# A change to a kernel

A Trainium2 kernel in raw Bass. Each change is traced through the code before it is run; then its result is given, and at the end why.

## The inputs

From the reference program:

~~~python
kernel_name = 'mk_hybrid_d1_jaxref_r8_64b8ea'
~~~

The reference program's inputs, by name, type and shape:

~~~text
L0_attn_a_embeddings: float32 [8, 512, 128]
L0_attn_a_W_Q: float32 [128, 128]
L0_attn_a_W_K: float32 [128, 128]
L0_attn_a_W_V: float32 [128, 128]
L0_attn_b_ln1_w: float32 [128]
L0_attn_b_ln1_b: float32 [128]
L0_attn_b_ln2_w: float32 [128]
L0_attn_b_ln2_b: float32 [128]
L0_attn_b_att_tmk: float32 [1, 1, 128]
L0_attn_b_att_tmv: float32 [1, 1, 128]
L0_attn_b_att_tmr: float32 [1, 1, 128]
L0_attn_b_time_decay: float32 [128]
L0_attn_b_time_first: float32 [128]
L0_attn_b_Wk: float32 [128, 128]
L0_attn_b_Wv: float32 [128, 128]
L0_attn_b_Wr: float32 [128, 128]
L0_attn_b_Wo: float32 [128, 128]
L0_attn_b_ffn_tmk: float32 [1, 1, 128]
L0_attn_b_ffn_tmr: float32 [1, 1, 128]
L0_attn_b_Wkey: float32 [512, 128]
L0_attn_b_Wrec: float32 [128, 128]
L0_attn_b_Wval: float32 [128, 512]
L0_ffn_Wg: float32 [128, 32]
L0_ffn_W1: float32 [32, 128, 64]
L0_ffn_W2: float32 [32, 64, 128]
L0_ffn_W3: float32 [32, 128, 64]
L0_ffn_Ws1: float32 [128, 128]
L0_ffn_Ws2: float32 [128, 128]
L0_ffn_Ws3: float32 [128, 128]
~~~

## The kernel

This version passes the check below. Parts that the changes do not touch are left out, as marked.

~~~python
from contextlib import ExitStack
from typing import NamedTuple
import concourse.bass as bass
from concourse import mybir
ALU = mybir.AluOpType
ACT = mybir.ActivationFunctionType
AX_X = mybir.AxisListType.X
F32 = mybir.dt.float32
F32R = mybir.dt.float32r
BF16 = mybir.dt.bfloat16
P = 128
B = 8
S = 512
D = 128
T = S // P
E = 32
H = 64
TOP_K = 4
CAPACITY = 4 * (B * S * TOP_K) // E
PAIRS = E * H // P
UNITS = PAIRS + 1
GROUPS = 4
GP = PAIRS // GROUPS
GRING = 2
# ... lines 25 to 30 stand in the diff
LOW_ON_POOL = ((4, 6, 7, 8, 11, 12, 14, 15), (4, 6, 8, 12, 14), (6, 10, 14), (6, 10, 11, 14), (0, 6, 8, 12, 14), (0, 3, 6, 7, 9, 12, 15), (0, 1, 4, 8, 14))
HIDDEN = 5
# ... lines 33 to 39 left out
FB = 4
EPS = 1e-5
SCALE = 1.0 / float(D) ** 0.5
MASKED = -1.0e30
NEVER = -1.0e38
BASE = 1
LN1_W, LN1_B, LN2_W, LN2_B, MIX_K, MIX_V, MIX_R, DECAY, FIRST, FMIX_K, FMIX_R = range(11)
M_K, M_V, M_R, M_O, M_REC, M_S1, M_S3, M_S2, M_VAL = 0, 1, 2, 3, 4, 5, 6, 7, 8
N_MATS = 12
class Plan(NamedTuple):
    g: int | None = None
    att: int | None = None
    begin: int | None = None
    finish: int | None = None
    out: int | None = None
    cmix: int | None = None
    pro: int | None = None
    mode: int = 0
def begun(g):
    return sum(1 for at in BEGIN_AT if at < g)
# ... lines 60 to 64 left out
def hybrid_kernel(nc, x_in, att_mats, mats, key_in, vecs, w_gate, w1_in, w3_in, w2_in, x_out):
    with ExitStack() as ctx:
# ... lines 67 to 70 left out
        def sem(name):
            return ctx.enter_context(nc.semaphore(name))
# ... lines 73 to 76 left out
        mt = sb("mt", [P, N_MATS, D])
        vec = sb("vec", [P, 11])
        wg = sb("wg", [P, E])
        w1h = sb("w1h", [P, UNITS, P], F32R)
        w1l = sb("w1l", [P, UNITS, P], F32R)
        w3h = sb("w3h", [P, UNITS, P], F32R)
        w3l = sb("w3l", [P, UNITS, P], F32R)
        key_h = sb("key_h", [P, FB * P], F32R)
        key_l = sb("key_l", [P, FB * P], F32R)
        w2h = sb("w2h", [P, UNITS, P], F32R)
        w2l = sb("w2l", [P, UNITS, P], F32R)
        w2f = sb("w2f", [P, len(NATIVE_UNITS), P])
        qk_m = sb("qk_m", [P, D])
        ident = sb("ident", [P, P])
        ident_b = sb("ident_b", [P, P], BF16)
        causal_b = sb("causal_b", [P, P], BF16)
# ... lines 93 to 98 left out
        a_ve = sb("a_ve", [P, T])
        a_rs = sb("a_rs", [P, T])
        a_xn = sb("a_xn", [P, T, D])
        a_xT = sb("a_xT", [P, 1 + S])
        a_g = sb("a_g", [P, S])
        a_v = sb("a_v", [P, T, D])
        a_p = sb("a_p", [P, S])
        a_pT = sb("a_pT", [P, S])
        a_mx = sb("a_mx", [P, T])
# ... lines 108 to 127 left out
        r_wT = sb("r_wT", [E, S])
        m_xh = sb("m_xh", [P, 2, S], F32R)
        m_xl = sb("m_xl", [P, 2, S], F32R)
        m_wb = sb("m_wb", [P, GRING * GP, S])
        w_stage = m_wb[:, :, :].rearrange("p a (b c) -> p (a b) c", c=P)
        m_th = sb("m_th", [P, 2, S])
        m_v = sb("m_v", [P, 2, S])
        m_h = sb("m_h", [P, HIDDEN, S])
# ... lines 136 to 141 stand in the diff
        t_xv = sb("t_xv", [P, S])
        t_xr = sb("t_xr", [P, S])
        t_k = sb("t_k", [P, S])
# ... lines 145 to 159 left out
        w2_stage = f_kk[:, :, :].rearrange("p a (b c) -> p (a b) c", c=P)
        f_hn, f_h, f_d, f_xk, f_xr = a_xn, a_xT, a_g, a_p, a_pT
# ... lines 162 to 168 stand in the diff
        pa = [bank("pa0"), bank("pa1")]
        pb = [bank("pb0"), bank("pb1")]
        py = bank("py")
        pq = bank("pq")
        pu, pv = bank("pu"), bank("pv")
        u_scratch = nc.dram_tensor("u_scratch", [KEPT, P, S], F32, kind="Internal").ap()
        w_scratch = nc.dram_tensor("w_scratch", [2 * B, GROUPS, GP, 2, S], F32, kind="Internal").ap()
        names = (
            "in_x0 in_x1 in_xr in_am in_vec in_wg in_w1 in_w3 in_w2 in_mt in_key "
            "c_pool c_dve c_dec0 c_dec c_qkm_ps c_qkm "
# ... lines 179 to 185 stand in the diff
            "f_stats f_mvs f_ve f_rstd f_nm f_hn f_tr f_h f_d f_xk f_xh f_xl f_key f_rk f_kk f_rec f_zero f_tr2 f_kv f_g f_x "
# ... lines 187 to 193 stand in the diff
                eng.wait_ge(sig[name], value)
        def done(n):
            return n + BASE
        block = ctx.enter_context(nc.Block())
        xv = x_in.rearrange("b (t p) d -> b p t d", p=P)
        ov = x_out.rearrange("b (t p) d -> b p t d", p=P)
        def layer_of(q):
            return (0 if q < B else 1) if isinstance(q, int) else (0 if q.max_val < B else 1)
# ... lines 202 to 221 left out
        def wait_weighted(eng, g, p):
# ... lines 223 to 230 stand in the diff
            return p in TANH_UNITS[is_late(g)]
# ... lines 232 to 251 left out
        def split_low(eng, g, p, signal):
            at = halves_at(g, p)
            eng.wait_ge(sig["m_hh"], split_units.index(UNITS * g + p) + 1)
            eng.tensor_tensor(m_hl[:, at, :], hidden(g, p), m_hh[:, at, :].bitcast(F32), ALU.subtract)\
# ... lines 256 to 261 stand in the diff
            if m < KEPT:
# ... lines 263 to 268 left out
        def _(sp):
# ... lines 270 to 275 left out
            for i, p in enumerate(NATIVE_UNITS):
                sp.dma_start(w2f[:, i, :], w2_in[:, p, :]).then_inc(sig["in_w2f"], 16)
            sp.dma_start(mt[:, :, :], mats).then_inc(sig["in_mt"], 16)
            sp.dma_start(key_stage, key_in).then_inc(sig["in_key"], 16)
            for c in range(2, B):
                sp.dma_start(chunk(c), xv[c]).then_inc(sig["in_xr"], 16)
            for name in ("m_v", "m_h", "m_y", "m_x"):
                sp.sem_inc(sig[name], BASE)
            def keep(it):
                if it.cmix is not None and it.cmix < KEPT:
                    sp.wait_ge(sig["u_out"], 16 * it.cmix + 16)
                    if it.cmix > 0:
                        sp.wait_ge(sig["f_x"], 2 * it.cmix)
                    sp.dma_start(wide(t_u2[:, :, :]), u_scratch[it.cmix]).then_inc(sig["u_in"], 16)
# ... lines 290 to 292 left out
            def spread_weights(q):
                sp.wait_ge(sig["r_wT"], q + 1)
                sp.dma_start(w_scratch[q].rearrange("j a h s -> (j a h) s"), r_wT[:, :]).then_inc(sig["w_out"], 16)
                sp.wait_ge(sig["w_out"], 16 * q + 16)
                for j in range(GROUPS):
# ... lines 298 to 314 stand in the diff
                                     w_scratch[q, j, :, h, :].partition_broadcast(H)).then_inc(wb_in[j], 16)
            def store(c):
                sp.wait_ge(sig["m_x"], done(B + c + 1))
# ... lines 318 to 328 left out
        def _(pool):
            pool.memset(ident[:, :], 0.0).then_inc(sig["c_pool"], 1)
            pool.memset(ident_b[:, :], 0.0).then_inc(sig["c_pool"], 1)
            pool.memset(causal_b[:, :], 0.0).then_inc(sig["c_pool"], 1)
# ... lines 333 to 339 stand in the diff
            pool.affine_select(out=causal_b[:, :], in_=causal_b[:, :], compare_op=ALU.is_ge, fill=MASKED, base=0,
# ... lines 341 to 346 stand in the diff
            def unit(g, p):
# ... lines 348 to 369 stand in the diff
                                       ALU.subtract).then_inc(sig["m_xl"], 1)
# ... lines 371 to 386 left out
            def channel_step(m, slot, mode):
# ... lines 388 to 391 left out
                if slot == (3, 5, 5, 5)[mode]:
                    rsqrt(a_rs[:, :], a_ve[:, :], "f_ve", m + 1, "f_rstd")
# ... lines 394 to 426 stand in the diff
                split_low(pool, 2 * B - 1, UNITS - 1, "m_hl_pool")
        @block.scalar
        def _(act):
# ... lines 430 to 435 left out
            def unit(g, p, late):
# ... lines 437 to 440 left out
                if p not in TANH_UNITS[late]:
                    ins = act.activation(m_th[:, p % 2, :], pa[p % 2][:, :], ACT.Silu)
                else:
# ... lines 444 to 495 stand in the diff
                    act.wait_ge(sig["t_nm"], 2 * m + 2)
# ... lines 497 to 570 left out
            def out_copy(g):
                if g is None or (isinstance(g, int) and g == 0):
# ... lines 573 to 581 stand in the diff
                    if slot == (3, 3, 2, 3, 3, 3, 3)[it.mode]:
                        out_copy(g)
                    if it.att is not None:
                        att_step(it.att, slot, it.mode)
# ... lines 586 to 596 stand in the diff
                split_high(2 * B - 1, p)
# ... lines 598 to 604 stand in the diff
                for t in range(T):
                    ins = pe.transpose(ps[:, P * t:P * (t + 1)], src[:, t, :], ident[:, :])
# ... lines 607 to 612 stand in the diff
# ... lines 613 to 626 left out
            def out_product(g, p):
# ... lines 628 to 633 stand in the diff
                    pe.matmul(py[:, :], w2f[:, NATIVE_UNITS.index(p), :], hidden(g, p), start=False, stop=False)\
                      .then_inc(sig["m_y"], 1)
# ... lines 636 to 647 left out
            def out_turn(g, ps, q=None):
# ... lines 649 to 651 left out
                if q is not None:
                    pe.wait_ge(sig["r_wT"], q)
                for t in range(T):
# ... lines 655 to 664 stand in the diff
                        pe.wait_ge(sig["m_x"], done(n_chunk))
                    pe.matmul(pv[:, :], qk_m[:, :], a_xT[:, 0:S], start=True, stop=True).then_inc(sig["a_gps"], 1)
                    for t in range(T):
# ... lines 668 to 714 stand in the diff
                    elif begin is not None:
                        pe.wait_ge(sig["t_h"], begin + 1)
                    elif not (isinstance(q, int) and q < 2):
                        pe.wait_ge(sig["m_x"], done(q - 1))
# ... lines 719 to 731 stand in the diff
                    for t in range(T):
                        later = T - t
                        pe.matmul(pq[:, E * (t + 1):E * (T + 1)].rearrange("p (a e) -> p a e", a=later),
                                  ones_b[:, :], r_sel[:, t:t + 1, :].broadcast_to([P, later, E]),
                                  start=(t == 0), stop=False, skip_group_check=True)
# ... lines 737 to 748 stand in the diff
                    pe.wait_ge(sig["r_wT"], q)
                    wait(pe, "t_u2", m)
# ... lines 751 to 770 left out
            def channel_step(m, slot, q, mode):
# ... lines 772 to 793 left out
                if slot == (16, 16, 16, 16)[mode]:
                    pe.wait_ge(sig["f_kk"], FB * m + FB)
                    for t in range(T):
                        for j in range(FB):
                            ins = pe.matmul(pu[:, P * t:P * (t + 1)], f_kk[:, j, P * t:P * (t + 1)],
# ... lines 799 to 811 stand in the diff
                        if slot == (5, 6, 4, 7, 4, 10, 4)[it.mode]:
                            out_turn(g, out_bank(it), it.pro)
                    if it.att is not None:
                        att_step(it.att, slot, g, it.begin is not None, it.mode)
                    if it.out is not None:
                        time_out(it.out, slot, it.pro, OUTS[it.mode])
# ... lines 818 to 832 stand in the diff
# ... lines 833 to 835 left out
        def _(dve):
# ... lines 837 to 877 left out
                    dve.tensor_tensor(gated(g, p), m_th[:, r, :], pb[r][:, :], ALU.mult).then_inc(sig["m_v"], 1)
# ... lines 879 to 890 left out
            def add_out(g, ps):
# ... lines 892 to 894 left out
# ... lines 895 to 943 stand in the diff
                dve.tensor_scalar(a_nm[:, a:b], a_mx[:, a:b], -SCALE, None, ALU.mult).then_inc(sig["a_nm"], 1)
            def add_att(n, i, tiles):
                a, b = tiles[0], tiles[-1] + 1
                dve.wait_ge(sig["a_exp"], 3 * n + i + 1)
                dve.reciprocal(a_ri[:, a:b], a_sum[:, a:b]).then_inc(sig["a_ri"], 1)
# ... lines 949 to 977 stand in the diff
                    dve.reciprocal(r_ri[:, :], r_sum[:, :]).then_inc(sig["r_ri"], 1)
                    dve.wait_ge(sig["r_ri"], q + 1)
# ... lines 980 to 986 stand in the diff
# ... lines 987 to 996 left out
# ... lines 997 to 1003 stand in the diff
                                      r_carry[:, :].unsqueeze(1).broadcast_to([P, T, E]), ALU.add).then_inc(sig["r_pos"], 1)
# ... lines 1005 to 1110 left out
                                             op0=ALU.mult, op1=ALU.add).then_inc(sig["f_x"], 1)
# ... lines 1112 to 1120 stand in the diff
                        add_out(g, out_bank(it))
                    if it.att is not None:
                        att_step(it.att, slot, it.mode)
                    if it.out is not None:
                        time_out(it.out, slot, OUTS[it.mode])
                    if it.begin is not None:
                        time_begin(it.begin, slot, BEGINS[it.mode])
# ... lines 1128 to 1140 stand in the diff
            for g in range(2 * B):
# ... lines 1142 to 1153 left out
        return np.ascontiguousarray(np.stack(blocks, axis=1))
# ... lines 1155 to 1178 left out
~~~

## The check

Each version is built for the chip and then run in the instruction-level simulator with its race detector on. The run must end, and the outputs must be finite and agree with the reference within bounds. A version can fail by a data race, a semaphore race, a deadlock, NaN or inf, wrong values, a read of memory that it has not written, or a refusal by the build. The simulator fills memory that was never written with NaN and refuses most reads of bytes that still belong to an earlier tile.

## Change 1, to the kernel above

~~~diff
--- before.py
+++ after.py
@@ -25,6 +25,7 @@
 LATE = B - 2
 LAG = 4
 SPLIT_LAG = 2
+OPENING = 40
 NATIVE_UNITS = (1, 3, 5, 7, 9, 11, 13, 15)
 MODES = (0, 0, 1, 1, 1, 1, 3, 4, 3, 4, 3, 4, 2, 5, 6, 6)
 NATIVE = ((9,), (1, 3, 5, 7, 9, 11, 13, 15), (1, 3, 5, 7, 9, 11, 13, 15), (1, 3, 5, 7, 9, 15), (1, 3, 5, 7, 9, 11, 13, 15), (1,), (9, 13))
@@ -136,6 +137,7 @@
         m_hh = sb("m_hh", [P, HALVES, S], F32R)
         m_hl = sb("m_hl", [P, HALVES, S], F32R)
         m_y = sb("m_y", [P, S])
+        spread = m_y[0:E, :].rearrange("e (p m) -> e p m", p=GP)
         t_u = sb("t_u", [P, T, D])
         t_h = sb("t_h", [P, 1 + S])
         t_xk = sb("t_xk", [P, S])
@@ -162,7 +164,7 @@
         f_g = a_p[:, :]
         f_tr = wide(a_v[:, :, :])
         r_xn, r_xT = t_k[:, :].rearrange("p (t d) -> p t d", t=T), t_v
-        key_stage = t_k[:, :]
+        key_stage = t_xk[:, :]
         r_nm, t_nm, f_nm = sb("r_nm", [P, T]), sb("t_nm", [P, 2 * T]), a_nm
         t_st, t_mv = sb("t_st", [P, T, 6]), sb("t_mv", [P, T, 2])
         t_ve, t_rs = sb("t_ve", [P, 2 * T]), sb("t_rs", [P, 2 * T])
@@ -179,7 +181,7 @@
             "a_stats a_mvs a_vedone a_rstd a_xn a_tr a_xT a_gps a_vps a_g a_v a_s a_mx a_nm a_exp a_pT a_pTs a_o a_ri a_add "
             "r_stats r_mvs r_vedone r_rstd r_nm r_xn r_tr r_xT m_xh m_xl r_lgps r_mx r_lg r_ex r_sum r_ri r_p r_top r_pad r_rep "
             "r_sel r_ws r_cnt r_pos r_w r_carry r_wTps r_wT w_out "
-            "c_wh c_wl m_a m_b m_th m_u m_u_late m_v m_h m_hh "
+            "c_w c_wb c_wbs m_a m_b m_th m_u m_u_late m_v m_h m_hh "
             "m_hl_dve m_hl_pool m_y m_ys m_yT m_x in_w2f u_out u_in "
             "t_stats t_mvs t_ve t_rstd t_nm t_hn t_tr t_h t_d t_xk t_kps t_vps t_rps t_k t_v t_r t_pp t_a0 t_a1 t_qq t_b0 t_b1 "
             "t_expa t_expb t_ev t_n2 t_aa t_bb t_n1 t_d1 t_den t_num t_ri t_y t_rw t_ops t_u t_u2 "
@@ -187,7 +189,6 @@
             "out_done stats_seen"
         ).split()
         sig = {n: sem("s_" + n) for n in names}
-        wb_first = [sem(f"s_wb_first{p}") for p in range(GP)]
         wb_in = [sem(f"s_wb_in{j}") for j in range(GROUPS)]
         def wait(eng, name, value):
             if not (isinstance(value, int) and value <= 0):
@@ -223,8 +224,6 @@
             if isinstance(g, int) and g < 0:
                 return
             eng.wait_ge(sig["m_h"], done(PAIRS * g + p + 1))
-        def front(step):
-            step(Plan(att=1, pro=0), lead=5)
         def is_late(g):
             return (g if isinstance(g, int) else g.max_val) >= LATE
         def by_tanh(g, p):
@@ -256,6 +255,12 @@
                .then_inc(sig[signal], 1)
         def chunk(c):
             return x_sb[:, c, :, :]
+        def att_places(n, i):
+            if n > 0:
+                return pv, a_p, pu, a_pT, pu
+            return ((pv, a_p, pb[0], a_pT, pu), (pa[0], m_th[:, 0, :], pb[1], m_v[:, 0, :], pv),
+                    (pa[1], m_th[:, 1, :], py, m_v[:, 1, :], pb[0]))[i]
+        W_UP, W_DOWN, W_SHARED, W_KEY = 6, 9, 15, 17
         def out_bank(it):
             return pq if it.begin is None and it.cmix is None else pv
         def kept(eng, m):
@@ -298,17 +303,13 @@
                     if j >= GRING:
                         sp.wait_ge(sig["m_h"], done(PAIRS * q + GP * (j - GRING + 1)))
                     elif isinstance(q, int) and q == 0:
-                        sp.wait_ge(sig["c_wl"], 2)
+                        sp.wait_ge(sig["c_w"], W_UP)
                     else:
                         sp.wait_ge(sig["m_h"], done(PAIRS * (q - 1) + GP * (GROUPS - GRING + j + 1)))
                     if j == GRING:
                         keep(plan(q))
                     at = GP * (j % GRING)
-                    if isinstance(q, int) and q == 0 and j == 0:
-                        for p in range(GP):
-                            for h in range(2):
-                                sp.dma_start(m_wb[H * h:H * (h + 1), p, :],
-                                             w_scratch[q, j, p, h, :].partition_broadcast(H)).then_inc(wb_first[p], 16)
+                    if q == 0 and j == 0:
                         continue
                     for h in range(2):
                         sp.dma_start(m_wb[H * h:H * (h + 1), at:at + GP, :],
@@ -333,7 +334,8 @@
             pool.memset(tri_b[:, :], 1.0).then_inc(sig["c_pool"], 1)
             pool.memset(ones_b[:, :], 1.0).then_inc(sig["c_pool"], 1)
             pool.memset(minus_half[:, :], -0.5).then_inc(sig["c_pool"], 1)
-            pool.wait_ge(sig["c_pool"], 6)
+            pool.memset(spread[:, :, :], 1.0).then_inc(sig["c_pool"], 1)
+            pool.wait_ge(sig["c_pool"], 7)
             for m in (ident, ident_b):
                 pool.affine_select(out=m[:, :], in_=m[:, :], compare_op=ALU.not_equal, fill=1.0, base=0,
                                    pattern=[[-1, P]], channel_multiplier=1).then_inc(sig["c_pool"], 1)
@@ -341,6 +343,11 @@
                                pattern=[[-1, P]], channel_multiplier=1).then_inc(sig["c_pool"], 1)
             pool.affine_select(out=tri_b[:, :], in_=tri_b[:, :], compare_op=ALU.is_ge, fill=0.0, base=0,
                                pattern=[[1, P]], channel_multiplier=-1).then_inc(sig["c_pool"], 1)
+            pool.affine_select(out=spread[:, :, :], in_=spread[:, :, :], compare_op=ALU.is_ge, fill=0.0, base=0,
+                               pattern=[[P, GP], [1, P]], channel_multiplier=-H).then_inc(sig["c_pool"], 1)
+            pool.wait_ge(sig["c_pool"], 12)
+            pool.affine_select(out=spread[:, :, :], in_=spread[:, :, :], compare_op=ALU.is_ge, fill=0.0, base=H - 1,
+                               pattern=[[-P, GP], [-1, P]], channel_multiplier=H).then_inc(sig["c_pool"], 1)
             def rsqrt(out, in_, ready, n, signal):
                 pool.wait_ge(sig[ready], n)
                 pool.tensor_tensor(out, in_, minus_half[:, 0:out.shape[1]], ALU.pow).then_inc(sig[signal], 1)
@@ -348,22 +355,20 @@
                 if p == PAIRS:
                     return
                 if isinstance(g, int) and g == 0 and p < GP:
-                    pool.wait_ge(wb_first[p], 32)
+                    pool.wait_ge(sig["c_wbs"], p + 1)
                 elif p % GP == 0:
                     pool.wait_ge(wb_in[p // GP], 32 * g + 32 if p else 32 * g)
                 pool.wait_ge(sig["m_v"], done(UNITS * g + p + 1))
                 wait_hidden(pool, g, p)
                 pool.tensor_tensor(hidden(g, p), gated(g, p), m_wb[:, p % (GRING * GP), :],
                                    ALU.mult).then_inc(sig["m_h"], 1)
-            def split_weights(blocks, high, low, src, loaded):
-                pool.wait_ge(sig[loaded[0]], 16)
-                pool.wait_ge(sig["c_wh"], loaded[1])
-                pool.tensor_tensor(low[:, blocks, :], src, high[:, blocks, :].bitcast(F32),
-                                   ALU.subtract).then_inc(sig["c_wl"], 1)
+            def att_step(n, slot, mode):
+                if slot == (0, 2, 1, 22)[mode]:
+                    rsqrt(a_rs[:, :], a_ve[:, :], "a_vedone", n + 1, "a_rstd")
             def pro_step(q, slot, mode):
-                if slot == (2, 4, 0, 0, 0, 2, 0)[mode]:
+                if slot == (2, 4, 0, 0, 0, 2, 0, 22)[mode]:
                     rsqrt(r_rs[:, :], r_ve[:, :], "r_vedone", q + 1, "r_rstd")
-                if slot == (7, 6, 5, 8, 14, 14, 11)[mode]:
+                if slot == (7, 6, 5, 8, 14, 14, 11, 26)[mode]:
                     pool.wait_ge(sig["r_xT"], q + 1)
                     pool.wait_ge(sig["m_xh"], q + 1)
                     pool.tensor_tensor(m_xl[:, q % 2, :], r_xT[:, :], m_xh[:, q % 2, :].bitcast(F32),
@@ -394,33 +399,26 @@
                 if slot == (7, 6, 6, 10)[mode]:
                     pool.wait_ge(sig["f_h"], m + 1)
                     pool.tensor_tensor(f_d[:, :], f_h[:, 1:1 + S], f_h[:, 0:S], ALU.subtract).then_inc(sig["f_d"], 1)
-            def iteration(it, lead=0):
+            def iteration(it):
                 g = it.g
-                for slot in range(-lead, UNITS + 1):
+                for slot in range(UNITS + 1):
                     if g is not None and slot < UNITS:
                         unit(g, slot)
                         before = unit_before(g, slot, 1)
                         if UNITS * g + slot > 0 and not native(*before) and low_on_pool(*before):
                             split_low(pool, *before, "m_hl_pool")
-                    if it.att is not None and slot == (0, 2)[it.mode]:
-                        rsqrt(a_rs[:, :], a_ve[:, :], "a_vedone", it.att + 1, "a_rstd")
+                    if it.att is not None:
+                        att_step(it.att, slot, it.mode)
                     if it.cmix is not None:
                         channel_step(it.cmix, slot, it.mode - 2)
                     if it.begin is not None:
                         time_begin(it.begin, slot, BEGINS[it.mode])
                     if it.pro is not None:
-                        pro_step(it.pro, slot + lead, it.mode)
-            iteration(Plan(att=0))
-            split_weights(slice(0, PAIRS), w1h, w1l, w_stage[:, 0:PAIRS, :], ("in_w1", 1))
-            split_weights(slice(0, PAIRS), w3h, w3l, w_stage[:, PAIRS:2 * PAIRS, :], ("in_w3", 2))
-            split_weights(slice(0, PAIRS), w2h, w2l, w2_stage, ("in_w2", 3))
-            split_weights(slice(PAIRS, UNITS), w1h, w1l, mt[:, M_S1:M_S1 + 1, :], ("in_mt", 4))
-            split_weights(slice(PAIRS, UNITS), w3h, w3l, mt[:, M_S3:M_S3 + 1, :], ("in_mt", 5))
-            split_weights(slice(PAIRS, UNITS), w2h, w2l, mt[:, M_S2:M_S2 + 1, :], ("in_mt", 6))
-            pool.wait_ge(sig["in_key"], 16)
-            pool.wait_ge(sig["c_wh"], 7)
-            pool.tensor_tensor(key_l[:, :], key_stage, key_h[:, :].bitcast(F32), ALU.subtract).then_inc(sig["c_wl"], 1)
-            front(iteration)
+                        pro_step(it.pro, slot, it.mode)
+            for slot in range(OPENING):
+                att_step(0, slot, 2)
+                att_step(1, slot, 3)
+                pro_step(0, slot, 7)
             for g in range(2 * B):
                 iteration(plan(g))
             if low_on_pool(2 * B - 1, UNITS - 1):
@@ -444,52 +442,64 @@
                     ins = act.activation(m_th[:, p % 2, :], pa[p % 2][:, :], ACT.Tanh, scale=0.5)
                 ins.then_inc(sig["m_th"], 1)
             def att_step(n, slot, mode):
-                if slot == (3, 5)[mode]:
+                if slot == (3, 5, 4, 25)[mode]:
                     act.wait_ge(sig["a_tr"], n + 1)
+                    if n == 1:
+                        act.wait_ge(sig["a_s"], 3)
                     act.activation(a_xT[:, 0:S], pu[:, :], ACT.Copy).then_inc(sig["a_xT"], 1)
-                if slot == (4, 9)[mode]:
+                if slot == (4, 9, 6, 27)[mode]:
                     act.wait_ge(sig["a_gps"], n + 1)
                     act.activation(a_g[:, :], pv[:, :], ACT.Copy).then_inc(sig["a_g"], 1)
                     act.wait_ge(sig["a_vps"], n + 1)
                     act.activation(wide(a_v[:, :, :]), pu[:, :], ACT.Copy).then_inc(sig["a_v"], 1)
-                if slot == (8, 10)[mode]:
+                if slot == (8, 10, 9, 29)[mode]:
                     att_exp(n, 0, (0, 1), (0, P))
-                if slot == (10, 10)[mode]:
+                if slot == (10, 10, 10, 31)[mode]:
                     turn_probs(n, 0, 3)
                     att_exp(n, 1, (2,), (0,))
-                if slot == (11, 13)[mode]:
+                if slot == (11, 13, 11, 33)[mode]:
                     turn_probs(n, 1, 3)
-                if slot == (12, 13)[mode]:
+                if slot == (12, 13, 11, 34)[mode]:
                     att_exp(n, 2, (3,), (0,))
-                if slot == (15, 14)[mode]:
+                if slot == (15, 14, 12, 35)[mode]:
                     turn_probs(n, 2, 4)
             def att_exp(n, i, tiles, at):
                 act.wait_ge(sig["a_nm"], 3 * n + i + 1)
-                wait(act, "a_pT", 3 * n + i)
+                scored, prob = att_places(n, i)[:2]
+                if n > 0:
+                    act.wait_ge(sig["a_pT"], 3 * n + i)
                 for t, o in zip(tiles, at):
-                    ins = act.activation(a_p[:, o:o + P * (t + 1)], pv[:, o:o + P * (t + 1)], ACT.Exp,
+                    ins = act.activation(prob[:, o:o + P * (t + 1)], scored[:, o:o + P * (t + 1)], ACT.Exp,
                                          bias=a_nm[:, t:t + 1], scale=SCALE, accum_out=a_sum[:, t:t + 1])
                 ins.then_inc(sig["a_exp"], 1)
             def turn_probs(n, i, blocks):
                 act.wait_ge(sig["a_pT"], 3 * n + i + 1)
-                act.activation(a_pT[:, 0:P * blocks], pu[:, 0:P * blocks], ACT.Copy).then_inc(sig["a_pTs"], 1)
+                turned, dst = att_places(n, i)[2:4]
+                act.activation(dst[:, 0:P * blocks], turned[:, 0:P * blocks], ACT.Copy).then_inc(sig["a_pTs"], 1)
             def pro_step(q, slot, cmix, mode):
-                if slot == (6, 7, 6, 3, 4, 8, 4)[mode]:
+                if slot == (6, 7, 6, 3, 4, 8, 4, 24)[mode]:
                     vectors_loaded()
                     act.wait_ge(sig["r_nm"], q + 1)
                     normalise(r_xn, chunk(sequence(q)), r_rs, r_nm, "r_xn")
-                if slot == (7, 7, 6, 7, 5, 12, 5)[mode]:
+                if slot == (7, 7, 6, 7, 5, 12, 5, 26)[mode]:
                     act.wait_ge(sig["r_tr"], q + 1)
                     wait(act, "t_n2", begun(q - 1))
                     act.activation(r_xT[:, :], router_bank(cmix)[:, :], ACT.Copy).then_inc(sig["r_xT"], 1)
                     act.activation(m_xh[:, q % 2, :], router_bank(cmix)[:, :], ACT.Copy).then_inc(sig["m_xh"], 1)
-                if slot == (8, 8, 9, 11, 9, 13, 6)[mode]:
+                if slot == (8, 8, 9, 11, 9, 13, 6, 29)[mode]:
                     act.wait_ge(sig["r_lg"], q + 1)
                     act.activation(wide(r_ex[:, :, :]), wide(r_lg[:, :, :]), ACT.Exp).then_inc(sig["r_ex"], 1)
-                if slot == (13, 13, 15, 14, 13, 14, 12)[mode]:
+                if slot == (13, 13, 15, 14, 13, 14, 12, 36)[mode]:
                     act.wait_ge(sig["r_wTps"], q + 1)
                     wait(act, "w_out", 16 * q)
                     act.activation(r_wT[:, :], pq[0:E, :], ACT.Copy).then_inc(sig["r_wT"], 1)
+            def spread_step(slot):
+                if slot == (37,)[0]:
+                    for p in range(GP):
+                        act.wait_ge(sig["c_wb"], p + 1)
+                        if p == 0:
+                            act.wait_ge(sig["c_w"], W_UP)
+                        act.activation(m_wb[:, p, :], (pq, py)[p % 2][:, :], ACT.Copy).then_inc(sig["c_wbs"], 1)
             def time_begin(m, slot, q, mode):
                 if slot == (4, 4, 4)[mode]:
                     vectors_loaded()
@@ -573,9 +583,9 @@
                     return
                 act.wait_ge(sig["m_y"], done(UNITS * g))
                 act.activation(m_y[:, :], py[:, :], ACT.Copy).then_inc(sig["m_ys"], 1)
-            def iteration(it, lead=0):
+            def iteration(it):
                 g = it.g
-                for slot in range(-lead, UNITS + 1):
+                for slot in range(UNITS + 1):
                     if g is not None and slot < UNITS:
                         unit(g, slot, is_late(g))
                         split_high(*unit_before(g, slot, SPLIT_LAG))
@@ -586,11 +596,14 @@
                     if it.cmix is not None:
                         channel_step(it.cmix, slot, it.mode - 2)
                     if it.pro is not None:
-                        pro_step(it.pro, slot + lead, it.cmix, it.mode)
+                        pro_step(it.pro, slot, it.cmix, it.mode)
                     if it.begin is not None:
                         time_begin(it.begin, slot, it.pro, BEGINS[it.mode])
-            iteration(Plan(att=0))
-            front(iteration)
+            for slot in range(OPENING):
+                att_step(0, slot, 2)
+                att_step(1, slot, 3)
+                pro_step(0, slot, None, 7)
+                spread_step(slot)
             for g in range(2 * B):
                 iteration(plan(g))
             for p in range(UNITS - SPLIT_LAG, UNITS):
@@ -598,7 +611,7 @@
             out_copy(2 * B)
         @block.tensor
         def _(pe):
-            pe.wait_ge(sig["c_pool"], 10)
+            pe.wait_ge(sig["c_pool"], 13)
             pe.wait_ge(sig["in_am"], 16)
             pe.matmul(pv[:, 0:D], am[:, 0, :], am[:, 1, :], start=True, stop=True).then_inc(sig["c_qkm_ps"], 1)
             def turn(ps, src, signal):
@@ -607,6 +620,10 @@
                 ins.then_inc(sig[signal], 1)
             def unit(g, p):
                 k = UNITS * g + p
+                if k == 0:
+                    pe.wait_ge(sig["c_w"], W_UP)
+                elif g == 0 and p == PAIRS:
+                    pe.wait_ge(sig["c_w"], W_SHARED)
                 if p == 0:
                     pe.wait_ge(sig["m_xl"], g + 1)
                     pe.wait_ge(sig["m_xh"], g + 1)
@@ -628,6 +645,9 @@
                 k = UNITS * g + p
                 if p == 0:
                     wait(pe, "m_ys", g)
+                    if g == 0:
+                        pe.wait_ge(sig["c_w"], W_DOWN)
+                        pe.wait_ge(sig["c_wbs"], GP)
                 if native(g, p):
                     pe.wait_ge(sig["in_w2f"], 16 * len(NATIVE_UNITS))
                     wait_weighted(pe, g, p)
@@ -655,10 +675,12 @@
                     ins = pe.transpose(ps[:, P * t:P * (t + 1)], m_y[:, P * t:P * (t + 1)], ident[:, :])
                 ins.then_inc(sig["m_yT"], 1)
             def att_step(n, slot, n_chunk, n_chunk_in_pv, mode):
-                if slot == (3, 5)[mode]:
+                if slot == (3, 5, 2, 23)[mode]:
                     pe.wait_ge(sig["a_xn"], n + 1)
+                    if n == 1:
+                        pe.wait_ge(sig["a_add"], 3)
                     turn(pu, a_xn, "a_tr")
-                if slot == (4, 7)[mode]:
+                if slot == (4, 7, 5, 26)[mode]:
                     pe.wait_ge(sig["c_qkm"], 1)
                     pe.wait_ge(sig["a_xT"], n + 1)
                     if n_chunk is not None and n_chunk_in_pv:
@@ -668,47 +690,55 @@
                         ins = pe.matmul(pu[:, P * t:P * (t + 1)], a_xT[:, P * t:P * (t + 1)], am[:, 2, :],
                                         start=True, stop=True)
                     ins.then_inc(sig["a_vps"], 1)
-                if slot == (6, 9)[mode]:
+                if slot == (6, 9, 7, 28)[mode]:
                     pe.wait_ge(sig["a_g"], n + 1)
-                    scores(n, (0, 1), (0, P))
-                if slot == (10, 10)[mode]:
+                    scores(n, 0, (0, 1), (0, P))
+                if slot == (10, 10, 10, 31)[mode]:
+                    probs(n, 0, 3)
+                if slot == (10, 10, 8, 31)[mode]:
+                    scores(n, 1, (2,), (0,))
+                if slot == (10, 10, 11, 31)[mode]:
                     pe.wait_ge(sig["a_v"], n + 1)
-                    probs(n, 0, 3)
-                    scores(n, (2,), (0,))
                     values(n, 0, (0, 1), (0, P))
-                if slot == (11, 12)[mode]:
+                if slot == (11, 12, 11, 32)[mode]:
                     probs(n, 1, 3)
-                if slot == (11, 13)[mode]:
-                    scores(n, (3,), (0,))
-                if slot == (12, 13)[mode]:
+                if slot == (11, 13, 8, 33)[mode]:
+                    scores(n, 2, (3,), (0,))
+                if slot == (12, 13, 12, 33)[mode]:
                     values(n, 1, (2,), (0,))
-                if slot == (13, 13)[mode]:
+                if slot == (13, 13, 12, 34)[mode]:
                     probs(n, 2, 4)
-                if slot == (16, 16)[mode]:
+                if slot == (16, 16, 13, 35)[mode]:
                     values(n, 2, (3,), (0,))
-            def scores(n, tiles, at):
+            def scores(n, i, tiles, at):
+                scored = att_places(n, i)[0]
+                if n > 0 and i > 0:
+                    pe.wait_ge(sig["a_exp"], 3 * n + i)
                 for t, o in zip(tiles, at):
                     q = slice(P * t, P * (t + 1))
-                    pe.matmul(pv[:, o:o + P * (t + 1)], a_g[:, q], a_xT[:, 0:P * (t + 1)], start=True, stop=False)
-                    ins = pe.matmul(pv[:, o + P * t:o + P * (t + 1)], ident_b[:, :], causal_b[:, :],
+                    pe.matmul(scored[:, o:o + P * (t + 1)], a_g[:, q], a_xT[:, 0:P * (t + 1)], start=True, stop=False)
+                    ins = pe.matmul(scored[:, o + P * t:o + P * (t + 1)], ident_b[:, :], causal_b[:, :],
                                     start=False, stop=True)
                 ins.then_inc(sig["a_s"], 1)
             def probs(n, i, blocks):
                 pe.wait_ge(sig["a_exp"], 3 * n + i + 1)
-                wait(pe, "a_add", 3 * n + i)
+                prob, turned = att_places(n, i)[1:3]
+                if n > 0:
+                    pe.wait_ge(sig["a_add"], 3 * n + i)
                 for j in range(blocks):
-                    ins = pe.transpose(pu[:, P * j:P * (j + 1)], a_p[:, P * j:P * (j + 1)], ident[:, :])
+                    ins = pe.transpose(turned[:, P * j:P * (j + 1)], prob[:, P * j:P * (j + 1)], ident[:, :])
                 ins.then_inc(sig["a_pT"], 1)
             def values(n, i, tiles, at):
                 pe.wait_ge(sig["a_pTs"], 3 * n + i + 1)
+                turned, out = att_places(n, i)[3:]
                 for t, o in zip(tiles, at):
                     for j in range(t + 1):
-                        ins = pe.matmul(pu[:, P * t:P * (t + 1)], a_pT[:, o + P * j:o + P * (j + 1)], a_v[:, j, :],
+                        ins = pe.matmul(out[:, P * t:P * (t + 1)], turned[:, o + P * j:o + P * (j + 1)], a_v[:, j, :],
                                         start=(j == 0), stop=(j == t))
                 ins.then_inc(sig["a_o"], 1)
             def pro_step(q, slot, begin, cmix, mode):
                 ps = router_bank(cmix)
-                if slot == (7, 7, 7, 8, 5, 11, 5)[mode]:
+                if slot == (7, 7, 7, 8, 5, 11, 5, 24)[mode]:
                     pe.wait_ge(sig["r_xn"], q + 1)
                     if cmix is not None:
                         pe.wait_ge(sig["m_x"], done(q - 1))
@@ -719,13 +749,15 @@
                     else:
                         wait(pe, "r_wT", q)
                     turn(ps, r_xn, "r_tr")
-                if slot == (8, 8, 8, 9, 7, 13, 6)[mode]:
+                if slot == (8, 8, 8, 9, 7, 13, 6, 27)[mode]:
+                    if q == 0:
+                        pe.wait_ge(sig["in_wg"], 16)
                     pe.wait_ge(sig["m_xh"], q + 1)
                     for t in range(T):
                         ins = pe.matmul(ps[:, E * t:E * (t + 1)], r_xT[:, P * t:P * (t + 1)], wg[:, :],
                                         start=True, stop=True)
                     ins.then_inc(sig["r_lgps"], 1)
-                if slot == (12, 12, 13, 13, 12, 14, 8)[mode]:
+                if slot == (12, 12, 13, 13, 12, 14, 8, 32)[mode]:
                     pe.wait_ge(sig["r_sel"], q + 1)
                     if begin is not None:
                         pe.wait_ge(sig["t_r"], begin + 1)
@@ -737,12 +769,20 @@
                         ins = pe.matmul(pq[:, E * t:E * (t + 1)], tri_b[:, :], r_sel[:, t, :],
                                         start=False, stop=(t == T - 1), skip_group_check=True)
                     ins.then_inc(sig["r_cnt"], 1)
-                if slot == (13, 13, 14, 14, 13, 15, 12)[mode]:
+                if slot == (13, 13, 14, 14, 13, 15, 12, 35)[mode]:
                     pe.wait_ge(sig["r_w"], q + 1)
                     pe.wait_ge(sig["r_carry"], q + 1)
                     for t in range(T):
                         ins = pe.transpose(pq[0:E, P * t:P * (t + 1)], r_w[:, t, :], ident[:, :])
                     ins.then_inc(sig["r_wTps"], 1)
+            def spread_step(slot):
+                if slot == (37,)[0]:
+                    pe.wait_ge(sig["r_wT"], 1)
+                    for p in range(GP):
+                        if p >= 2:
+                            pe.wait_ge(sig["c_wbs"], p - 1)
+                        pe.matmul((pq, py)[p % 2][:, :], spread[:, p, :], r_wT[:, :], start=True, stop=True)\
+                          .then_inc(sig["c_wb"], 1)
             def time_begin(m, slot, q, cmix, mode):
                 if slot == (6, 5, 6)[mode]:
                     pe.wait_ge(sig["t_hn"], m + 1)
@@ -799,13 +839,15 @@
                                             mt[:, M_VAL + j, :], start=(j == 0), stop=(j == FB - 1))
                     ins.then_inc(sig["f_kv"], 1)
             def key(m, j, ps):
+                if m == 0 and j == 0:
+                    pe.wait_ge(sig["c_w"], W_KEY)
                 block = slice(P * j, P * (j + 1))
                 pe.matmul(ps[:, :], key_h[:, block], f_xh[:, :], start=True, stop=False)
                 pe.matmul(ps[:, :], key_l[:, block], f_xh[:, :], start=False, stop=False)
                 pe.matmul(ps[:, :], key_h[:, block], f_xl[:, :], start=False, stop=True).then_inc(sig["f_key"], 1)
-            def iteration(it, lead=0):
+            def iteration(it):
                 g = it.g
-                for slot in range(-lead, UNITS):
+                for slot in range(UNITS):
                     if g is not None:
                         unit(g, slot)
                         out_step(g, slot)
@@ -818,15 +860,15 @@
                     if it.cmix is not None:
                         channel_step(it.cmix, slot, it.pro, it.mode - 2)
                     if it.pro is not None:
-                        pro_step(it.pro, slot + lead, it.begin, it.cmix, it.mode)
+                        pro_step(it.pro, slot, it.begin, it.cmix, it.mode)
                     if it.begin is not None:
                         time_begin(it.begin, slot, it.pro, it.cmix, BEGINS[it.mode])
-            iteration(Plan(att=0))
-            pe.wait_ge(sig["in_wg"], 16)
-            front(iteration)
+            for slot in range(OPENING):
+                att_step(0, slot, None, False, 2)
+                att_step(1, slot, None, False, 3)
+                pro_step(0, slot, None, None, 7)
+                spread_step(slot)
             pe.wait_ge(sig["in_mt"], 16)
-            pe.wait_ge(sig["c_wl"], 7)
-            pe.wait_ge(sig["c_wh"], 7)
             for g in range(2 * B):
                 iteration(plan(g))
             for p in range(UNITS - LAG, UNITS):
@@ -895,49 +937,67 @@
                 dve.wait_ge(sig["m_yT"], g)
                 dve.tensor_tensor(wide(chunk(c)), wide(chunk(c)), ps[:, :], ALU.add).then_inc(sig["m_x"], 1)
             def att_step(n, slot, mode):
-                if slot == (0, 2)[mode]:
-                    if isinstance(n, int):
-                        dve.wait_ge(sig["in_x0" if n == 0 else "in_x1"], 16)
+                if slot == (0, 2, 0, 21)[mode]:
+                    if n < 2:
+                        dve.wait_ge(sig["in_x1" if n else "in_x0"], 16)
                     row_stats(chunk(n), a_st, a_mv, n, "a_stats", "a_mvs")
                     dve.tensor_scalar(a_ve[:, 0:T], a_mv[:, :, 1], EPS, None, ALU.add).then_inc(sig["a_vedone"], 1)
-                if slot == (1, 3)[mode]:
+                if slot == (1, 3, 1, 22)[mode]:
                     dve.wait_ge(sig["a_rstd"], n + 1)
+                    if n == 1:
+                        dve.wait_ge(sig["a_tr"], 1)
                     normalise(a_xn, chunk(n), a_mv, a_rs, "a_xn")
-                if isinstance(n, int) and n == 0:
-                    if slot == (2, 3)[mode]:
-                        high_part(0, "in_w1", 0)
-                    if slot == (5, 6)[mode]:
-                        high_part(1, "in_w3", 0)
-                    if slot == (11, 13)[mode]:
-                        high_part(2, "in_w2", 0)
-                    if slot == (11, 13)[mode]:
-                        for i in range(3):
-                            high_part(i, "in_mt", 1)
-                        dve.wait_ge(sig["in_key"], 16)
-                        dve.tensor_copy(key_h[:, :], key_stage).then_inc(sig["c_wh"], 1)
-                if slot == (6, 9)[mode]:
+                if slot == (6, 9, 7, 29)[mode]:
                     row_max(n, 0, (0, 1), (0, P))
-                if slot == (10, 10)[mode]:
+                if slot == (10, 10, 8, 32)[mode]:
                     row_max(n, 1, (2,), (0,))
                     add_att(n, 0, (0, 1))
-                if slot == (11, 13)[mode]:
+                if slot == (11, 13, 9, 34)[mode]:
                     row_max(n, 2, (3,), (0,))
                     add_att(n, 1, (2,))
-                if slot == (17, 17)[mode]:
+                if slot == (17, 17, 13, 36)[mode]:
                     add_att(n, 2, (3,))
-            def high_part(i, loaded, shared):
-                high = (w1h, w3h, w2h)[i]
+            def weights_step(slot):
+                w1, w3 = w_stage[:, 0:PAIRS, :], w_stage[:, PAIRS:2 * PAIRS, :]
+                first, second = slice(0, PAIRS // 2), slice(PAIRS // 2, PAIRS)
+                if slot == (2,)[0]:
+                    high_part(w1h[:, 0:PAIRS, :], w1, "in_w1")
+                if slot == (3,)[0]:
+                    low_part(w1l[:, first, :], w1[:, first, :], w1h[:, first, :], 1)
+                if slot == (4,)[0]:
+                    low_part(w1l[:, second, :], w1[:, second, :], w1h[:, second, :], 1)
+                if slot == (5,)[0]:
+                    high_part(w3h[:, 0:PAIRS, :], w3, "in_w3")
+                if slot == (6,)[0]:
+                    low_part(w3l[:, first, :], w3[:, first, :], w3h[:, first, :], 4)
+                if slot == (6,)[0]:
+                    low_part(w3l[:, second, :], w3[:, second, :], w3h[:, second, :], 4)
+                if slot == (9,)[0]:
+                    high_part(w2h[:, 0:PAIRS, :], w2_stage, "in_w2")
+                if slot == (10,)[0]:
+                    low_part(w2l[:, first, :], w2_stage[:, first, :], w2h[:, first, :], 7)
+                if slot == (11,)[0]:
+                    low_part(w2l[:, second, :], w2_stage[:, second, :], w2h[:, second, :], 7)
+                if slot == (24,)[0]:
+                    high_part(w1h[:, PAIRS, :], mt[:, M_S1, :], "in_mt")
+                    high_part(w3h[:, PAIRS, :], mt[:, M_S3, :], "in_mt")
+                    high_part(w2h[:, PAIRS, :], mt[:, M_S2, :], "in_mt")
+                    low_part(w1l[:, PAIRS, :], mt[:, M_S1, :], w1h[:, PAIRS, :], 10)
+                    low_part(w3l[:, PAIRS, :], mt[:, M_S3, :], w3h[:, PAIRS, :], 11)
+                    low_part(w2l[:, PAIRS, :], mt[:, M_S2, :], w2h[:, PAIRS, :], 12)
+                if slot == (25,)[0]:
+                    high_part(key_h[:, :], key_stage, "in_key")
+                    low_part(key_l[:, :], key_stage, key_h[:, :], 16)
+            def high_part(high, src, loaded):
                 dve.wait_ge(sig[loaded], 16)
-                if shared:
-                    m = (M_S1, M_S3, M_S2)[i]
-                    dve.tensor_copy(high[:, PAIRS, :], mt[:, m, :]).then_inc(sig["c_wh"], 1)
-                else:
-                    src = (w_stage[:, 0:PAIRS, :], w_stage[:, PAIRS:2 * PAIRS, :], w2_stage)[i]
-                    dve.tensor_copy(high[:, 0:PAIRS, :], src).then_inc(sig["c_wh"], 1)
+                dve.tensor_copy(high, src).then_inc(sig["c_w"], 1)
+            def low_part(low, src, high, made):
+                dve.wait_ge(sig["c_w"], made)
+                dve.tensor_tensor(low, src, high.bitcast(F32), ALU.subtract).then_inc(sig["c_w"], 1)
             def row_max(n, i, tiles, at):
                 dve.wait_ge(sig["a_s"], 3 * n + i + 1)
                 for t, o in zip(tiles, at):
-                    ins = dve.tensor_reduce(a_mx[:, t:t + 1], pv[:, o:o + P * (t + 1)], AX_X, ALU.max)
+                    ins = dve.tensor_reduce(a_mx[:, t:t + 1], att_places(n, i)[0][:, o:o + P * (t + 1)], AX_X, ALU.max)
                 ins.then_inc(sig["a_mx"], 1)
                 dve.wait_ge(sig["a_mx"], 3 * n + i + 1)
                 a, b = tiles[0], tiles[-1] + 1
@@ -949,29 +1009,29 @@
                 dve.wait_ge(sig["a_ri"], 3 * n + i + 1)
                 dve.wait_ge(sig["a_o"], 3 * n + i + 1)
                 for t in tiles:
-                    ins = dve.scalar_tensor_tensor(out=chunk(n)[:, t, :], in0=pu[:, P * t:P * (t + 1)],
+                    ins = dve.scalar_tensor_tensor(out=chunk(n)[:, t, :], in0=att_places(n, i)[4][:, P * t:P * (t + 1)],
                                                    scalar=a_ri[:, t:t + 1], in1=chunk(n)[:, t, :],
                                                    op0=ALU.mult, op1=ALU.add)
                 ins.then_inc(sig["a_add"], 1)
             def pro_step(q, slot, cmix, mode):
-                if slot == (2, 4, 0, 0, 0, 1, 0)[mode]:
+                if slot == (2, 4, 0, 0, 0, 1, 0, 21)[mode]:
                     if layer_of(q) == 0:
                         dve.wait_ge(sig["a_add"], 3 * q + 3)
                     else:
                         dve.wait_ge(sig["f_x"], 2 * (q - B) + 2)
                     row_stats(chunk(sequence(q)), r_st, r_mv, q, "r_stats", "r_mvs")
                     dve.tensor_scalar(r_ve[:, :], r_mv[:, :, 1], EPS, None, ALU.add).then_inc(sig["r_vedone"], 1)
-                if slot == (5, 6, 1, 2, 1, 7, 1)[mode]:
+                if slot == (5, 6, 1, 2, 1, 7, 1, 23)[mode]:
                     dve.wait_ge(sig["r_rstd"], q + 1)
                     shifts(r_nm[:, :], r_mv, r_rs[:, :], "r_nm")
-                if slot == (7, 7, 7, 9, 8, 12, 5)[mode]:
+                if slot == (7, 7, 7, 9, 8, 12, 5, 28)[mode]:
                     dve.wait_ge(sig["r_lgps"], q + 1)
                     lg = router_bank(cmix)[:, 0:T * E].rearrange("p (t e) -> p t e", t=T)
                     dve.tensor_reduce(r_mx[:, :], lg, AX_X, ALU.max).then_inc(sig["r_mx"], 1)
                     dve.wait_ge(sig["r_mx"], q + 1)
                     dve.tensor_tensor(r_lg[:, :, :], lg, r_mx[:, :].unsqueeze(2).broadcast_to([P, T, E]),
                                       ALU.subtract).then_inc(sig["r_lg"], 1)
-                if slot == (9, 8, 9, 10, 9, 13, 6)[mode]:
+                if slot == (9, 8, 9, 10, 9, 13, 6, 30)[mode]:
                     dve.wait_ge(sig["r_ex"], q + 1)
                     dve.tensor_reduce(r_sum[:, :], r_ex[:, :, :], AX_X, ALU.add).then_inc(sig["r_sum"], 1)
                     dve.wait_ge(sig["r_sum"], q + 1)
@@ -980,7 +1040,7 @@
                     dve.scalar_tensor_tensor(out=r_p[:, :, 0:E], in0=r_ex[:, :, :], scalar=1.0,
                                              in1=r_ri[:, :].unsqueeze(2).broadcast_to([P, T, E]),
                                              op0=ALU.mult, op1=ALU.mult).then_inc(sig["r_p"], 1)
-                if slot == (10, 10, 11, 11, 10, 13, 6)[mode]:
+                if slot == (10, 10, 11, 11, 10, 13, 6, 31)[mode]:
                     constants_set()
                     dve.wait_ge(sig["r_p"], q + 1)
                     for t in range(T):
@@ -997,7 +1057,7 @@
                     dve.tensor_scalar(r_sel[:, :, :], r_rep[:, :, 0:E], 0.0, None, ALU.is_lt).then_inc(sig["r_sel"], 1)
                     dve.wait_ge(sig["r_sel"], q + 1)
                     dve.tensor_tensor(r_ws[:, :, :], r_sel[:, :, :], r_p[:, :, 0:E], ALU.mult).then_inc(sig["r_ws"], 1)
-                if slot == (11, 12, 13, 12, 12, 13, 11)[mode]:
+                if slot == (11, 12, 13, 12, 12, 13, 11, 33)[mode]:
                     dve.wait_ge(sig["r_cnt"], q + 1)
                     wait(dve, "r_carry", q)
                     dve.tensor_tensor(r_pos[:, :, :], pq[:, 0:T * E].rearrange("p (t e) -> p t e", t=T),
@@ -1112,9 +1172,9 @@
             def invert(i):
                 part = slice(P * i, P * (i + 1))
                 dve.reciprocal(t_ri[:, part], t_d1[:, part]).then_inc(sig["t_ri"], 1)
-            def iteration(it, lead=0):
+            def iteration(it):
                 g = it.g
-                for slot in range(-lead, UNITS + 1):
+                for slot in range(UNITS + 1):
                     if g is not None and slot < UNITS:
                         unit(g, slot, is_late(g))
                     if slot == (5, 6, 6, 7, 4, 10, 3)[it.mode]:
@@ -1128,13 +1188,16 @@
                     if it.finish is not None:
                         time_finish(it.finish, slot, FINISHES[it.mode])
                     if it.pro is not None:
-                        pro_step(it.pro, slot + lead, it.cmix, it.mode)
+                        pro_step(it.pro, slot, it.cmix, it.mode)
                     if it.cmix is not None:
                         channel_step(it.cmix, slot, it.mode - 2)
-            iteration(Plan(att=0))
+            for slot in range(OPENING):
+                att_step(0, slot, 2)
+                att_step(1, slot, 3)
+                pro_step(0, slot, None, 7)
+                weights_step(slot)
             dve.wait_ge(sig["c_dec0"], 1)
             dve.tensor_scalar(decay[:, :], decay[:, :], -1.0, None, ALU.mult).then_inc(sig["c_dec"], 1)
-            front(iteration)
             dve.wait_ge(sig["in_xr"], 16 * (B - 2))
             dve.wait_ge(sig["in_vec"], 16)
             dve.wait_ge(sig["c_dec"], 1)
~~~

### Trace

1. Hunks in order.
 - Constant `OPENING = 40`.
 - `spread`, a view [32, 4, 128] of `m_y`.
 - `key_stage` moves from `t_k` to `t_xk`.
 - Semaphores `c_wh`, `c_wl` become `c_w`, `c_wb`, `c_wbs`; `wb_first` goes.
 - `att_places` and the constants W_UP=6, W_DOWN=9, W_SHARED=15, W_KEY=17.
 - SP drops the first broadcast (q=0, j=0).
 - Pool adds one memset and two selects for `spread`, loses its weight splits, gets opening slots.
 - ACT gets opening slots, `spread_step`, other places for attention 0.
 - PE waits `c_pool` 13, gets split weight waits, new slots and `spread_step`.
 - DVE gets `weights_step` and opening slots.

2. `c_pool` count. Memsets: ident, ident_b, causal_b, tri_b, ones_b, minus_half, spread = 7, matching `wait_ge(sig["c_pool"], 7)`. Selects: ident 8, ident_b 9, causal_b 10, tri_b 11, spread 12. `pool.wait_ge(sig["c_pool"], 12)` precedes the second select on `spread`, which gives 13. PE's wait for 13 covers them all.

3. Is `spread` the right matrix? The first select keeps 128p + m - 64e >= 0, the second 63 - 128p - m + 64e >= 0. So e = 2p + m//64. With `"j a h s -> (j a h) s"`, e = 8j + 2a + h and p = 4j + a, so e = 2p + h. The matmul has K = 32, M = 128, N = 512: one full bank, with row m = `r_wT` row 2p + m//64. This is what the broadcast DMA delivered.

4. `c_w` count. DVE slot 2: 1. Slots 3, 4 (wait 1): 2, 3. Slot 5: 4. Slot 6 twice (wait 4): 5, 6 = W_UP. Slot 9: 7. Slots 10, 11 (wait 7): 8, 9 = W_DOWN. Slot 24: highs 10, 11, 12; lows waiting 10, 11, 12 give 13, 14, 15 = W_SHARED. Slot 25: 16, then wait 16, 17 = W_KEY. Only DVE increments it, so each threshold has one meaning.

5. Are the weight waits removed from PE all replaced? `c_wl` 7 and `c_wh` 7 stood before the loop. Now `unit(0,0)` waits 6, `unit(0,16)` waits 15, `out_product(0,0)` waits 9, and the shared w2 follows `unit(0,16)` on PE's in-order matmuls. `key` waits 17 at m=0, j=0. The caller of `key` is left out; its first call with j=0 is the natural order.

6. Attention 0, PE order: turn to pu (2); pv and pu products (5); scores 0 in pv (7); scores 1 in pa0 and 2 in pa1 (8); probs 0 to pb0 (10); values 0 to pu, probs 1 to pb1 (11); values 1 to pv, probs 2 to py (12); values 2 to pb0 (13). Does values 0 overwrite an unread pu? `pe.wait_ge(sig["a_v"], n + 1)` stands right before it. Values 1 into pv: old readers are row_max 0 and exp 0; `a_pTs` 2 follows `a_exp` 1 on ACT, which followed `a_nm` 1. Values 2 into pb0: its reader, turn_probs 0, precedes `a_pTs` 3 on ACT's FIFO.

7. Can attention 0 lock up? DVE slot 8 issues row_max 1 and then add_att 0, which needs `a_o` 1. PE slot 11 needs `a_pTs` 1 from ACT slot 10, whose `a_pT` 1 needs `a_exp` 1, hence `a_nm` 1. ACT's next, exp 1, needs `a_nm` 2, made before add_att 0. DVE slot 9 row_max 2 frees exp 2; add_att 1 needs `a_o` 2 from PE slot 12, fed by turn_probs 1, which ACT issues before exp 2. Every wait points backwards.

8. Attention 1 reuses pu, pv, a_xT, a_xn. PE's `a_add` 3 covers DVE's reads of pu, pv, pb0. ACT's `a_s` 3 covers PE's reads of a_xT; DVE's `a_tr` 1 covers a_xn. `a_p` waits `a_pT` 3. Probs 0 into pu at slot 31 now stands before the `a_v` wait: does it race with the copy of pu? It waits `a_exp` 4, and ACT copied `a_v` at slot 27 ahead of that exp; ACT is strict FIFO by the Trainium skill's "TensorE: Matmul & The Clock Gate". Ordered.

9. Attention 1 with the router, slots 28 to 36. DVE 28 needs `r_lgps` from PE 27; DVE 29 needs `a_s` 4 from PE 28; ACT 29 does exp 0 then r_ex; DVE 30 takes r_ex. DVE 32: row_max 1, then add_att 0 needs `a_o` 4 (PE 31). PE 32: probs 1 needs `a_add` 4, then the counts. DVE 33 reads the counts, DVE 34 does row_max 2 and add_att 1 (PE 33). PE 34 needs `a_exp` 6 and `a_add` 5; PE 35 needs `r_w`. ACT 36 copies `r_wT`. No cycle. The router bank for `cmix=None` is left out.

10. `spread_step`: PE waits `r_wT` 1, writes pq (p=0), py (p=1), then pq after `c_wbs` 1 and py after `c_wbs` 2. ACT waits `c_wb` p+1 and `c_w` 6 before the first write to `m_wb`, whose rows 0..3 held w1. py's earlier reader, turn_probs 2 of attention 0, is long done. Next py write: `out_product(0,0)` waits `c_wbs` 4. Next pq write: router 1 at slot 7, after that same wait at unit slot 4.

11. `m_wb` supply. Pool waits `c_wbs` p+1 for p = 0..3 of g=0. For p=4, `wb_in[1]` >= 32; for g=1, p=0, `32 * g` = 32, right since `wb_in[0]` skipped one turn. SP's j=1 writes rows 4..7 (w3's stage) after `c_w` 6; j=2 writes rows 0..3 after `m_h` done(4), behind Pool's reads.

12. Borrowed buffers. `m_th` and `m_v` held probabilities, read by PE before its first unit; the unit's ACT and DVE writes follow PE's later matmuls. `m_y` is rewritten in `out_copy` after `m_y` done(17), behind the spread matmuls on PE. `r_wT` for q=1 is written by ACT after it saw `c_wb` 4, plus `w_out` 16.

13. `t_k` versus `t_xk`: `r_xn` is written at ACT slot 24, while the key is read at DVE slot 25. Left in `t_k` it would be overwritten, so the move is needed. Later `t_xk` writers follow the time step's DVE statistics, issued after the opening. Its other aliases, if any, are left out.

14. Legality: DVE subtracts read two SBUF operands from partition 0 and write F32R, as Pool did. GpSimd touches only SBUF here. `att_places` operands each stay within one bank; row_max reads one PSUM input, add_att one PSUM and one SBUF. The tuples gain entries 2, 3 (attention) and 7 (router), and the calls pass those.

15. Weighing: no fault was reached. The riskiest new access is the reuse of py and pq by `spread` next to the first output products; `pe.wait_ge(sig["c_wbs"], GP)` closes it. Remaining doubt lies in left-out users of `t_xk` and in the router bank. The forecast is a pass.

Verdict before the run: it passes the check (chance of passing: 86 in 100).

### Result

The version failed with a semaphore race.

~~~text
SemaphoreRace: Pool (I-401) increments semaphore 175:s_m_h from 2 to 3 and is not ordered after Activation (I-1701)'s wait for it >= 2, which can be met by SP (I-75) (incremented it to 1) and also by this update: on hardware the wait may pass after either.
~~~

## Trying a fix

Activation's wait for `m_h` >= 2, likely the first weighted unit, counts SP's `sp.sem_inc(sig[name], BASE)` (0 to 1) and Pool's unit 0 (1 to 2). Pool's unit 1 raises it from 2 to 3. It follows unit 0 in Pool's order, but nothing puts it after SP's increment or Activation's wait. If SP is late, Pool alone could supply both counts.

Before, Pool waited for `wb_first[p]`, whose DMAs SP issued after the increments. The new `pool.wait_ge(sig["c_wbs"], p + 1)` goes back only to ACT, PE and DVE, so that order is lost.

One repair is to put SP's increments before every engine's units. DVE waits for `in_mt` in slot 24 and PE before its main loop, so making the increments before that DMA is issued covers `m_v`, `m_h`, `m_y` and `m_x` together. A further wait in Pool alone would cover only `m_h`.

~~~diff
--- before.py
+++ after.py
@@ -281,10 +281,10 @@
             for i, p in enumerate(NATIVE_UNITS):
                 sp.dma_start(w2f[:, i, :], w2_in[:, p, :]).then_inc(sig["in_w2f"], 16)
+            for name in ("m_v", "m_h", "m_y", "m_x"):
+                sp.sem_inc(sig[name], BASE)
             sp.dma_start(mt[:, :, :], mats).then_inc(sig["in_mt"], 16)
             sp.dma_start(key_stage, key_in).then_inc(sig["in_key"], 16)
             for c in range(2, B):
                 sp.dma_start(chunk(c), xv[c]).then_inc(sig["in_xr"], 16)
-            for name in ("m_v", "m_h", "m_y", "m_x"):
-                sp.sem_inc(sig[name], BASE)
             def keep(it):
                 if it.cmix is not None and it.cmix < KEPT:
~~~

DVE passes `in_mt` before its first `m_v` increment, and Pool's wait for `m_v` >= 2 needs that increment, so both Pool increments now follow SP's. PE passes `in_mt` before it first raises `m_y`, and DVE before `m_x`. No count or buffer changes, and SP's increments wait for nothing new, so no deadlock is added. The remaining risk is a second fault hidden behind this one, in the rearranged opening or in left-out users of `t_xk`. Chance of passing: 83 in 100.

The patched version passed the check.

The run confirms that making SP's increments before the `in_mt` DMA removes the race; the patched version was not run on a chip. It cures the fault with real order on waits already present and gives up no printed overlap or part of the change. That it covers `m_v`, `m_y` and `m_x` too was not tested alone. The chain behind `c_wbs` is not "only to ACT, PE and DVE": DVE's `in_key` wait reaches an SP load issued before the increments. Nor would a further wait in Pool, placed after SP's increments, cover only `m_h`: PE's native output products wait for Pool's weighted units before they raise `m_y`, and DVE's `m_x` follows `m_y` through `m_ys` and `m_yT`, so the order would be handed on; how PE's other products wait is left out. In the printed code `m_v` alone has no such path, because DVE raises it ahead of Pool. Likewise "before every engine's units" asks more than this race needs: SP's increment of `m_h` before Pool's uncounted one is enough.

## Why change 1 failed

The settled rule for a wait for at least a count: an increment it did not count, and that could meet it in place of one it counted, must be ordered after the wait, or after all the increments it counted. Before the change, the first broadcast's completion gave that second order.

On a chip, by the code's arithmetic, SP supplies at most 1, so reaching n + 1 still needs n Pool increments. A late SP only delays the wait: checker only (not run).

The trace in hindsight. No step visited `for name in ("m_v", "m_h", "m_y", "m_x"):` with its `sem_inc`. Step 11 treated the swap of `wb_first` for `c_wbs` purely as proof that `m_wb` held data. Its `wb_in` wait also ties Pool to SP's later instructions, but that starts at p=4, after the first four units.

Step 4 asked the right question of `c_w`, "Only DVE increments it, so each threshold has one meaning", and it was not asked of `m_h`. Listing the incrementers of `m_h` and walking back from Pool's first one, through `c_wbs`, `c_wb`, `r_wT` and the loads, was possible before the run.

Step 15 looked to the bank reuse in pq and py, which the line it quotes closes, and left the semaphore offset open. The patched version kept that bank reuse as it was and passed.

To carry over. When a change replaces a DMA wait by another engine's signal, check which semaphore increments the old wait also ordered, above all a one-time offset added by the engine that issued the DMA.
